# A change to a kernel

A Trainium2 kernel in raw Bass. Each change is traced through the code before it is run; then its result is given, and at the end why.

## The inputs

From the reference program:

~~~python
kernel_name = 'mk_hybrid_d1_jaxref_r4_0a09bd'
~~~

The reference program's inputs, by name, type and shape:

~~~text
L0_attn_a_sequence: float32 [1, 4096, 256]
L0_attn_a_A: float32 [256, 16]
L0_attn_a_W_B: float32 [16, 256]
L0_attn_a_b_B: float32 [16]
L0_attn_a_W_C: float32 [16, 256]
L0_attn_a_b_C: float32 [16]
L0_attn_a_W_Delta: float32 [1, 256]
L0_attn_a_b_Delta: float32 [1]
L0_attn_a_bias_Delta: float32 [1]
L0_attn_b_Wq: float32 [256, 256]
L0_attn_b_bq: float32 [256]
L0_attn_b_Wk: float32 [256, 256]
L0_attn_b_bk: float32 [256]
L0_attn_b_Wv: float32 [256, 256]
L0_attn_b_bv: float32 [256]
L0_attn_b_Wo: float32 [256, 256]
L0_attn_b_bo: float32 [256]
L0_ffn_theta: float32 [256, 256]
L0_ffn_phi: float32 [256, 256]
L0_ffn_theta_noise: float32 [256, 256]
L0_ffn_phi_noise: float32 [256, 256]
~~~

## The kernel

This version passes the check below. Parts that the changes do not touch are left out, as marked.

~~~python
from contextlib import ExitStack
import numpy as np
import concourse.bass as bass
from concourse import mybir
F32 = mybir.dt.float32
BF16 = mybir.dt.bfloat16
ACT = mybir.ActivationFunctionType
ALU = mybir.AluOpType
AXX = mybir.AxisListType.X
P = 128
S = 4096
D = 256
DH = D // P
NT = S // P
TPC = 4
CH = TPC * P
NC = S // CH
NS = 16
CPT = P // NS
NJ = D // CPT
NJH = NJ // DH
SC = 1024
NSC = S // SC
TPS = SC // P
H = 16
DK = D // H
EPS = 1e-5
NPART = 3
Q_SLOTS = (0, 0, 0, 1, 1, 2)
K_SLOTS = (0, 1, 2, 0, 1, 0)
KR = DK * len(Q_SLOTS)
KM = KR + NPART
SCALE = 0.25
QH = S // 2
NKT = S // P
STEPS = 2 * NKT
SB = 3
VW = 32
PBUF = 4
QT = QH // P
MAXU = QT * NC
MAXP = MAXU // 2
LEAD = 20
TURN_AT = 3
SLOTS = MAXP + 1
TWO_PI = 2 * np.pi
C1, C2 = 6.28125, float(np.float32(TWO_PI - 6.28125))
C3 = TWO_PI - C1 - C2
ROUND = 1.5 * 2 ** 23
PI_IN = 3.1415925
class Chain:
    def __init__(self, eng, done, base=0):
        self.eng, self.done, self.base, self.n = eng, done, base, 0
    def link(self, ins):
        ins.then_inc(self.done, 1)
        self.n += 1
        self.eng.wait_ge(self.done, self.base + self.n)
class Mem:
    pass
def make_sems(nc, ctx, stage, names):
    return [ctx.enter_context(nc.semaphore(f"{stage}_{n}")) for n in names.split()]
def looped(eng, n, body):
    with eng.Fori(0, n - 1) as i:
        body(i, True)
    body(n - 1, False)
def later(n):
    return not isinstance(n, int) or n > 0
def ends_apart(eng, n, body):
    body(0, True, False)
    with eng.Fori(1, n - 1) as i:
        body(i, False, False)
    body(n - 1, False, True)
def wait_apart(eng, sem, value, passed):
    eng.wait_ge(sem, value)
    eng.sem_inc(passed, 1)
def layer_stats(nc, mem, tile):
    return nc.vector.bn_stats(mem.six[:, tile, :], mem.x[:, tile, :])
def aggregate_stats(nc, mem, done):
    for t in range(NT):
        last = nc.vector.bn_aggr(mem.mv[:, t, :], mem.six[:, t, :])
    last.then_inc(done, 1)
def norm_tiles(nc, mem, chunk, done):
    for k in range(TPC):
        t = chunk * TPC + k
        last = nc.vector.tensor_scalar(mem.xn[:, k, :], mem.x[:, t, :], mem.mv[:, t, 0:1],
                                       mem.rstd[:, t, 0:1], ALU.subtract, ALU.mult)
    last.then_inc(done, 1)
def transpose_chunk(nc, out, src, ident):
    for h in range(DH):
        for k in range(TPC):
            last = nc.tensor.transpose(out[:, h, k * P:(k + 1) * P], src[:, k, h * P:(h + 1) * P], ident[:])
    return last
def norm_and_project(nc, mem, io):
# ... lines 94 to 162 stand in the diff
                for r in range(4):
# ... lines 164 to 224 stand in the diff
            return ctx.enter_context(nc.sbuf_tensor(name, shape, dt))
        decay = sb("decay", [P, 2, SC], F32)
        w = sb("scan_w", [P, 2, SC], F32)
        u = sb("scan_u", [P, 2, SC], F32)
        st = sb("scan_state", [P, 2, SC], F32)
        hc = sb("scan_hc", [P, 2, SC], F32)
        ysb = sb("scan_y", [P, SC], F32)
        xr = ctx.enter_context(nc.psum_tensor("x_spread", [P, 2, SC], F32))
        yb = ctx.enter_context(nc.psum_tensor("y_sum", [P, SC], F32))
        ty = ctx.enter_context(nc.psum_tensor("y_tokens", [P, TPS, P], F32))
        (xr_ready, w_done, decay_ready, u_done, scan_done, carry_saved, hc_done, y_done, y_copied, y_turned,
         x_added, act_passed, pool_passed) = make_sems(
            nc, ctx, "ss", "xr w decay u scan carry hc y ycopied yturned xadded actpassed poolpassed")
        with nc.Block() as block:
            @block.tensor
            def _(pe):
                def spread_x(c, j, n):
                    pe.wait_ge(w_done, n + 1)
                    for b in range(SC // CH):
                        for part in range(NPART):
                            last = nc.tensor.matmul(
                                xr[:, j % 2, b * CH:(b + 1) * CH], mem.spread[:, j % NJH, :],
                                mem.xp[:, part, j // NJH, bass.ds(c * SC + b * CH, CH)],
                                start=(part == 0), stop=(part == NPART - 1))
                    last.then_inc(xr_ready, 1)
                def turn_y(k):
                    pe.wait_ge(y_copied, k)
                    pe.wait_ge(x_added, k)
                    for t in range(TPS):
                        last = nc.tensor.transpose(ty[:, t, :], ysb[:, t * P:(t + 1) * P], mem.ident[:])
                    last.then_inc(y_turned, 1)
                def chunk(c, first, last_chunk):
                    for j in range(NJ):
                        n, k, jj = c * NJ + j, c * DH + j // NJH, j % NJH
                        if j < NJ - 3:
                            spread_x(c, j + 3, n + 3)
                        elif not last_chunk:
                            spread_x(c + 1, j + 3 - NJ, n + 3)
                        pe.wait_ge(hc_done, n + 3)
                        if jj == 0 and not (first and j == 0):
                            pe.wait_ge(y_copied, k)
                        g, r = jj // 4, jj % 4
                        for b in range(SC // CH):
                            last = nc.tensor.matmul(
                                yb[32 * g:32 * g + 32, b * CH:(b + 1) * CH], mem.gather[:, j, :],
                                hc[:, j % 2, b * CH:(b + 1) * CH], start=(r == 0), stop=(r == 3),
                                tile_position=(0, 32 * g))
                        last.then_inc(y_done, 1)
                        if jj == 2 and not (first and j < NJH):
                            turn_y(k)
                spread_x(0, 0, 0)
                spread_x(0, 1, 1)
                spread_x(0, 2, 2)
                ends_apart(pe, NSC, chunk)
                turn_y(NSC * DH)
            @block.scalar
            def _(act):
                act.sem_inc(scan_done, 2)
                act.sem_inc(y_turned, 1)
                def copy_y(k):
                    act.wait_ge(y_done, k * NJH + 2)
                    act.wait_ge(y_turned, k)
                    nc.scalar.activation(ysb[:], yb[:], ACT.Copy).then_inc(y_copied, 1)
                def chunk(c, first, last_chunk):
                    for j in range(NJ):
                        wait_apart(act, scan_done, c * NJ + j + 1, act_passed)
                        nc.scalar.activation(decay[:, j % 2, :], mem.delta[:, bass.ts(c, SC)], ACT.Exp,
                                             scale=mem.a_scale[:, j:j + 1]).then_inc(decay_ready, 1)
                        if j % NJH == 2 and not (first and j < NJH):
                            copy_y(c * DH + j // NJH)
                ends_apart(act, NSC, chunk)
                copy_y(NSC * DH)
            @block.vector
            def _(dve):
                dve.sem_inc(w_done, 2)
                dve.sem_inc(x_added, 1)
                def add_y(k, tile, half):
                    dve.wait_ge(y_turned, k + 1)
                    xs = mem.x[:, bass.ds(tile, TPS), half * P:(half + 1) * P]
                    nc.vector.tensor_tensor(xs, ty[:], xs, ALU.add).then_inc(x_added, 1)
                def times_b(c, j, n):
                    dve.wait_ge(xr_ready, n + 1)
                    nc.vector.tensor_tensor(w[:, j % 2, :], xr[:, j % 2, :], mem.b_rep[:, bass.ts(c, SC)],
                                            ALU.mult).then_inc(w_done, 1)
                def chunk(c, first, last_chunk):
                    for j in range(NJ):
                        n, b = c * NJ + j, j % 2
                        dve.wait_ge(w_done, n + 3)
                        dve.wait_ge(decay_ready, n + 1)
                        nc.vector.scalar_tensor_tensor(u[:, b, :], decay[:, b, :], -1.0, w[:, b, :], ALU.add,
                                                       ALU.mult).then_inc(u_done, 1)
                        if j < NJ - 1:
                            times_b(c, j + 1, n + 1)
                        elif not last_chunk:
                            times_b(c + 1, 0, n + 1)
                        dve.wait_ge(u_done, n + 1)
                        dve.wait_ge(hc_done, n + 1)
                        dve.wait_ge(carry_saved, n + NJ - 1)
                        nc.vector.tensor_tensor_scan(st[:, b, :], decay[:, b, :], u[:, b, :], mem.carry[:, j:j + 1],
                                                     ALU.mult, ALU.add).then_inc(scan_done, 1)
                        if j % NJH == 4 and not (first and j < NJH):
                            add_y(c * DH + j // NJH, (c - 1) * TPS if j < NJH else c * TPS, 1 if j < NJH else 0)
                times_b(0, 0, 0)
                ends_apart(dve, NSC, chunk)
                add_y(NSC * DH, (NSC - 1) * TPS, 1)
                dve.wait_ge(x_added, NSC * DH + 1)
                for t in range(NT):
                    layer_stats(nc, mem, t)
            @block.gpsimd
            def _(pool):
                pool.sem_inc(carry_saved, NJ)
                pool.sem_inc(hc_done, 2)
                pool.sem_inc(y_done, 2)
                def chunk(c, first, last_chunk):
                    for j in range(NJ):
                        n, b = c * NJ + j, j % 2
                        wait_apart(pool, scan_done, n + 3, pool_passed)
                        nc.gpsimd.tensor_copy(mem.carry[:, j:j + 1], st[:, b, SC - 1:SC]).then_inc(carry_saved, 1)
                        wait_apart(pool, y_done, n + 1, pool_passed)
                        nc.gpsimd.tensor_tensor(hc[:, b, :], st[:, b, :], mem.c_rep[:, bass.ts(c, SC)],
                                                ALU.mult).then_inc(hc_done, 1)
                ends_apart(pool, NSC, chunk)
def ffn_weights(nc, mem, io):
    with ExitStack() as ctx:
        def sb(name, shape, dt):
            return ctx.enter_context(nc.sbuf_tensor(name, shape, dt))
        ang = sb("angle", [P, DH, 2, D], F32)
        noise = sb("angle_noise", [P, DH, 2, D], F32)
        turns = sb("angle_turns", [P, DH, 2, D], F32)
        loaded, step, ready = make_sems(nc, ctx, "fw", "loaded step ready")
        with nc.Block() as block:
            @block.sync
            def _(sp):
                for n, (w, e) in enumerate(((io.theta, io.theta_noise), (io.phi, io.phi_noise))):
                    sp.dma_start(ang[:, :, n, :], w.rearrange("(h p) o -> p h o", p=P)).then_inc(loaded, 16)
                    sp.dma_start(noise[:, :, n, :], e.rearrange("(h p) o -> p h o", p=P)).then_inc(loaded, 16)
            @block.vector
            def _(dve):
                steps = Chain(dve, step)
                dve.wait_ge(loaded, 64)
                steps.link(nc.vector.tensor_tensor(ang[:], ang[:], noise[:], ALU.add))
                steps.link(nc.vector.tensor_scalar(turns[:], ang[:], 1 / TWO_PI, None, ALU.mult))
# ... lines 367 to 377 left out
def ffn(nc, mem, stage, out=None):
    with ExitStack() as ctx:
        def sb(name, shape):
            return ctx.enter_context(nc.sbuf_tensor(f"{stage}_{name}", shape, F32))
        UT = 2
        NU = NT // UT
        xn = sb("xn", [P, 2, UT, D])
        xnt = sb("xnt", [P, 2, DH, UT * P])
        sq = sb("sq", [P, 2, UT, 2, D])
        amp = sb("amp", [P, 2, UT, D])
        std = sb("std", [P, NT, 1])
        tp = ctx.enter_context(nc.psum_tensor(f"{stage}_tp", [P, 2, DH, UT * P], F32))
        ri = ctx.enter_context(nc.psum_tensor(f"{stage}_ri", [P, 2, UT, 2, D], F32))
        (std_ready, rstd_ready, xn_ready, t_ready, xnt_ready, ri_ready, sq_ready, sum_ready, amp_ready, x_ready,
         stats_done, stored, dve_passed) = make_sems(
            nc, ctx, stage, "std rstd xn t xnt ri sq sum amp x stats stored passed")
        with nc.Block() as block:
            @block.scalar
            def _(act):
                act.wait_ge(stats_done, 1)
                nc.scalar.activation(std[:], mem.mv[:, :, 1:2], ACT.Sqrt, bias=mem.eps[:, 0:1]).then_inc(std_ready, 1)
                def copy_turned(u, b):
                    act.wait_ge(t_ready, u + 1)
                    if later(u - 1):
                        act.wait_ge(ri_ready, u - 1)
                    nc.scalar.activation(xnt[:, b], tp[:, b], ACT.Copy).then_inc(xnt_ready, 1)
                def roots(u, b):
# ... lines 405 to 407 left out
                    nc.scalar.activation(amp[:, b], sq[:, b, :, 0, :], ACT.Sqrt).then_inc(amp_ready, 1)
# ... lines 409 to 423 left out
            def _(dve):
                def normalise(u, b):
                    if later(u - 1):
                        dve.wait_ge(t_ready, u - 1)
                    for k in range(UT):
                        t = u * UT + k
                        last = nc.vector.tensor_scalar(xn[:, b, k, :], mem.x[:, t, :], mem.mv[:, t, 0:1],
                                                       mem.rstd[:, t, 0:1], ALU.subtract, ALU.mult)
                    last.then_inc(xn_ready, 1)
                def add_amp(u, b):
                    dve.wait_ge(amp_ready, u + 1)
                    xs = mem.x[:, bass.ts(u, UT), :]
                    nc.vector.tensor_tensor(xs, xs, amp[:, b], ALU.add).then_inc(x_ready, 1)
                def stats(u):
# ... lines 438 to 441 left out
                def pair(i, first, last_pair):
                    for b in range(2):
# ... lines 444 to 449 left out
                        nc.vector.tensor_tensor(sq[:, b, :, 0, :], sq[:, b, :, 0, :], sq[:, b, :, 1, :],
                                                ALU.add).then_inc(sum_ready, 1)
# ... lines 452 to 454 left out
                dve.wait_ge(std_ready, 1)
                nc.vector.reciprocal(mem.rstd[:], std[:]).then_inc(rstd_ready, 1)
                dve.wait_ge(rstd_ready, 1)
# ... lines 458 to 463 left out
            def _(pe):
                def turn(u, b):
                    pe.wait_ge(xn_ready, u + 1)
                    if later(u - 1):
                        pe.wait_ge(xnt_ready, u - 1)
                    for h in range(DH):
                        for k in range(UT):
                            last = nc.tensor.transpose(tp[:, b, h, k * P:(k + 1) * P], xn[:, b, k, h * P:(h + 1) * P],
                                                       mem.ident[:])
                    last.then_inc(t_ready, 1)
                def pair(i, first, last_pair):
                    for b in range(2):
                        u = 2 * i + b
                        pe.wait_ge(xnt_ready, u + 1)
# ... lines 478 to 489 left out
            if out is not None:
                @block.sync
                def _(sp):
                    ov = out.rearrange("a (t p) d -> (a p) t d", p=P)
                    with sp.Fori(0, NC) as i:
                        sp.wait_ge(x_ready, 2 * i + 2)
                        sp.dma_start(ov[:, bass.ts(i, TPC), :], mem.x[:, bass.ts(i, TPC), :]).then_inc(stored, 16)
                    sp.wait_ge(stored, 16 * NC)
def attention_project(nc, mem, io):
    with ExitStack() as ctx:
        def sb(name, shape, dt):
            return ctx.enter_context(nc.sbuf_tensor(name, shape, dt))
        NU = 2 * DH
# ... lines 503 to 508 left out
        xn = sb("ap_xn", [P, 2, TPC, D], F32)
        xnt = sb("ap_xnt", [P, 2, DH, CH], F32)
        std = sb("ap_std", [P, NT, 1], F32)
# ... lines 512 to 514 left out
        rest = sb("roped_rest", [P, NU, CH], F32)
        parts = sb("roped_parts", [P, NU, NPART, CH], BF16)
        tp = ctx.enter_context(nc.psum_tensor("ap_tp", [P, DH, CH], F32))
        vb = ctx.enter_context(nc.psum_tensor("ap_v", [P, TPC, D], F32))
        qb = ctx.enter_context(nc.psum_tensor("ap_qk", [P, NU, CH], F32))
        (loaded, trig_loaded, std_ready, rstd_ready, xn_ready, t_ready, xnt_ready, v_ready, v_read, qk_ready,
         swap_ready, terms, roped_ready, hi_ready, rest_ready, mid_ready, lo_ready, stats_done) = make_sems(
            nc, ctx, "ap", "loaded trig std rstd xn t xnt v vread qk swap terms roped hi rest mid lo stats")
        stored = make_sems(nc, ctx, "ap", "stored0 stored1 stored2 stored3")
        with nc.Block() as block:
            @block.sync
            def _(sp):
                sp.dma_start(w_v[:], io.w_v.rearrange("(h p) o -> p h o", p=P)).then_inc(loaded, 16)
                sp.dma_start(b_v[:], io.b_v).then_inc(loaded, 16)
                for a in range(2):
                    sp.dma_start(w_qk[:, a], io.w_qk[a].rearrange("(h p) o -> p h o", p=P)).then_inc(loaded, 16)
                sp.dma_start(b_qk[:], io.b_qk).then_inc(loaded, 16)
                sp.dma_start(trig[:], io.trig.rearrange("r p t -> p r t")).then_inc(trig_loaded, 16)
                with sp.Fori(0, NC) as i:
                    for n in range(NU):
                        a, h = n // DH, n % DH
                        sp.wait_ge(lo_ready, i * NU + n + 1)
# ... lines 537 to 540 left out
                for s in stored:
                    sp.wait_ge(s, 32 * NC)
            @block.scalar
            def _(act):
                act.wait_ge(stats_done, 1)
                nc.scalar.activation(std[:], mem.mv[:, :, 1:2], ACT.Sqrt, bias=mem.eps[:, 0:1]).then_inc(std_ready, 1)
                def copy_turned(i, b):
                    act.wait_ge(t_ready, i + 1)
                    if later(i - 1):
                        act.wait_ge(qk_ready, (i - 1) * NU)
                    nc.scalar.activation(xnt[:, b], tp[:], ACT.Copy).then_inc(xnt_ready, 1)
                def high(g, n):
                    act.wait_ge(roped_ready, g + 1)
                    if later(g - NU + 1):
                        act.wait_ge(stored[n], (g - n) * (32 // NU))
                    nc.scalar.activation(parts[:, n, 0], roped[:, n], ACT.Copy).then_inc(hi_ready, 1)
                def middle(g, n):
                    act.wait_ge(rest_ready, g + 1)
                    nc.scalar.activation(parts[:, n, 1], rest[:, n], ACT.Copy).then_inc(mid_ready, 1)
                def pair(p, first, last_pair):
                    for b in range(2):
                        i = 2 * p + b
                        for n in range(NU):
# ... lines 564 to 568 left out
                            nc.scalar.activation(swapped[HP:P, n], qb[0:HP, n], ACT.Copy).then_inc(swap_ready, 1)
# ... lines 570 to 581 left out
            def _(pool):
                def what_hi_leaves(g, n):
                    pool.wait_ge(hi_ready, g + 1)
                    if later(g - NU + 1):
                        pool.wait_ge(lo_ready, g - NU + 1)
                    nc.gpsimd.tensor_tensor(rest[:, n], roped[:, n], parts[:, n, 0],
                                            ALU.subtract).then_inc(rest_ready, 1)
                def chunk(i, first, last_chunk):
                    for n in range(NU):
                        g = i * NU + n
                        pool.wait_ge(terms, g + 1)
                        if later(g - NU + 1):
                            pool.wait_ge(rest_ready, g - NU + 1)
                        nc.gpsimd.tensor_tensor(roped[:, n], term[:, n, 0], term[:, n, 1],
                                                ALU.add).then_inc(roped_ready, 1)
                        if later(g):
                            what_hi_leaves(g - 1, (n - 1) % NU)
# ... lines 599 to 601 left out
            def _(dve):
                def normalise(i, b):
                    if later(i - 1):
                        dve.wait_ge(t_ready, i - 1)
                    for k in range(TPC):
                        t = i * TPC + k
                        last = nc.vector.tensor_scalar(xn[:, b, k, :], mem.x[:, t, :], mem.mv[:, t, 0:1],
                                                       mem.rstd[:, t, 0:1], ALU.subtract, ALU.mult)
                    last.then_inc(xn_ready, 1)
                def low(g, n):
                    dve.wait_ge(mid_ready, g + 1)
                    nc.vector.tensor_tensor(parts[:, n, 2], rest[:, n], parts[:, n, 1], ALU.subtract).then_inc(lo_ready, 1)
                def pair(p, first, last_pair):
                    for b in range(2):
# ... lines 616 to 619 left out
                        for k in range(TPC):
                            last = nc.vector.tensor_tensor(mem.v[:, i * TPC + k, :], vb[:, k, :], b_v[:], ALU.add)
                        last.then_inc(v_read, 1)
                        for n in range(NU):
# ... lines 624 to 629 left out
                            nc.vector.scalar_tensor_tensor(term[:, n, 1], swapped[:, n], b_qk[:, 1, a, h:h + 1],
                                                           trig[:, 1, bass.ts(i, CH)], ALU.add,
                                                           ALU.mult).then_inc(terms, 1)
# ... lines 633 to 635 left out
                dve.wait_ge(std_ready, 1)
                nc.vector.reciprocal(mem.rstd[:], std[:]).then_inc(rstd_ready, 1)
                dve.wait_ge(rstd_ready, 1)
                normalise(0, 0)
                normalise(1, 1)
                dve.wait_ge(loaded, 80)
# ... lines 642 to 646 left out
            def _(pe):
                def turn(i, b):
                    pe.wait_ge(xn_ready, i + 1)
                    for h in range(DH):
                        for k in range(TPC):
                            last = nc.tensor.transpose(tp[:, h, k * P:(k + 1) * P], xn[:, b, k, h * P:(h + 1) * P],
                                                       mem.ident[:])
                    last.then_inc(t_ready, 1)
                def pair(p, first, last_pair):
                    for b in range(2):
                        i = 2 * p + b
                        pe.wait_ge(xnt_ready, i + 1)
# ... lines 659 to 678 left out
def attention(nc, mem):
    with ExitStack() as ctx:
        def sb(name, shape, dt):
            return ctx.enter_context(nc.sbuf_tensor(name, shape, dt))
# ... lines 683 to 720 left out
        with nc.Block() as block:
# ... lines 722 to 882 left out
            def _(dve):
# ... lines 884 to 889 left out
                def split_max(h, half):
                    b, cols = 2 * h + half, slice(half * QT, (half + 1) * QT)
                    dve.wait_ge(max_read, pair_slot(h, half, MAXP - 1) + 1)
                    steps = Chain(dve, split_step, b * 4)
# ... lines 894 to 899 left out
                def copy_turned(h, half, last=False):
                    if later(2 * h + half):
                        dve.wait_ge(max_moved, (2 * h + half) * (16 * NPART))
                    dve.wait_ge(max_ready, turn_slot(h, half, last) + 1)
                    copy = nc.vector.tensor_copy(max_rows[:], turned(half, last))
                    copy.then_inc(max_copied, 1)
                    dve.wait_ge(max_copied, 2 * h + half + 1)
                    dve.sem_inc(max_read, 1)
# ... lines 908 to 926 left out
def attention_output(nc, mem, io):
    with ExitStack() as ctx:
        def sb(name, shape, dt):
            return ctx.enter_context(nc.sbuf_tensor(name, shape, dt))
# ... lines 931 to 943 left out
        with nc.Block() as block:
# ... lines 945 to 954 left out
            def _(pool):
# ... lines 956 to 958 left out
                nc.gpsimd.affine_select(out=v, in_=v, compare_op=ALU.not_equal, fill=1.0, base=0,
                                        pattern=[[-NC * H // DH, DH], [-1, NC], [-NC, H // DH], [0, DK]],
                                        channel_multiplier=1).then_inc(one_hot, 1)
# ... lines 962 to 989 left out
            def _(dve):
                def normalise(i):
                    dve.wait_ge(att_loaded[i], 16)
                    dve.wait_ge(rows_ready, i + 1)
                    if i >= 2:
                        dve.wait_ge(o_ready, i - 1)
                    nc.vector.tensor_tensor(att_n[:, i % 2], bc[:, i % 2], att[:, :, i * CH:(i + 1) * CH],
                                            ALU.mult).then_inc(att_ready, 1)
# ... lines 998 to 1010 left out
def hybrid_kernel(nc, io, out):
    with ExitStack() as ctx:
        def sb(name, shape, dt, where=ctx):
            return where.enter_context(nc.sbuf_tensor(name, shape, dt))
        mem = Mem()
        mem.x = sb("x_res", [P, NT, D], F32)
        mem.xn = sb("xn", [P, TPC, D], F32)
        mem.six = sb("bn_six", [P, NT, 6], F32)
        mem.mv = sb("mean_var", [P, NT, 2], F32)
        mem.rstd = sb("rstd", [P, NT, 1], F32)
        mem.ident = sb("ident", [P, P], F32)
        mem.ident_b = sb("ident_b", [P, P], BF16)
        mem.eps = sb("eps", [P, 1], F32)
        mem.w_ffn = sb("w_ffn", [P, DH, 2 * D], F32)
        with ExitStack() as scan:
            mem.xp = sb("x_parts", [P, NPART, DH, S], BF16, scan)
            mem.b_rep = sb("b_rep", [P, S], F32, scan)
            mem.c_rep = sb("c_rep", [P, S], F32, scan)
            mem.delta = sb("delta", [P, S], F32, scan)
            mem.a_scale = sb("a_scale", [P, NJ], F32, scan)
            mem.spread = sb("spread", [P, NJH, P], BF16, scan)
            mem.gather = sb("gather", [P, NJ, 32], F32, scan)
            mem.carry = sb("carry", [P, NJ], F32, scan)
# ... lines 1034 to 1037 left out
        mem.qk_parts = nc.dram_tensor("qk_parts", [2, NPART, 2, D // 2, S], BF16, kind="Internal").ap()
        attn = ExitStack()
        mem.v = sb("v_all", [P, NKT, D], F32, attn)
        attention_project(nc, mem, io)
        mem.att_t = nc.dram_tensor("att_t", [D, S], F32, kind="Internal").ap()
        mem.sums = nc.dram_tensor("att_sums", [H * NC, CH], F32, kind="Internal").ap()
# ... lines 1044 to 1052 left out
def kernel(**inputs):
# ... lines 1054 to 1060 left out
    arrays = {
        "x": a["attn_a_sequence"],
        "a_tiles": a["attn_a_A"].reshape(NJ, P).T,
        "w_bcd": np.stack([by_state(a["attn_a_W_B"]), by_state(a["attn_a_W_C"]),
                           np.tile(a["attn_a_W_Delta"].T, (1, P))], axis=1),
        "bias_bcd": np.stack([np.tile(a["attn_a_b_B"], CPT), np.tile(a["attn_a_b_C"], CPT),
                              np.tile(a["attn_a_b_Delta"], P), np.tile(a["attn_a_bias_Delta"], P)], axis=1),
# ... lines 1068 to 1072 left out
        "w_v": a["attn_b_Wv"], "b_v": np.tile(a["attn_b_bv"], (P, 1)),
        "w_o": a["attn_b_Wo"], "b_o": np.tile(a["attn_b_bo"], (P, 1)),
# ... lines 1075 to 1077 left out
    io = Mem()
    arrays = {f"in_{name}": np.ascontiguousarray(value) for name, value in arrays.items()}
    for name, value in arrays.items():
        io.__dict__[name.removeprefix("in_")] = nc.dram_tensor(name, value.shape, F32, kind="ExternalInput").ap()
# ... lines 1082 to 1085 left out
~~~

## The check

Each version is built for the chip and then run in the instruction-level simulator with its race detector on. The run must end, and the outputs must be finite and agree with the reference within bounds. A version can fail by a data race, a semaphore race, a deadlock, NaN or inf, wrong values, a read of memory that it has not written, or a refusal by the build. The simulator fills memory that was never written with NaN and refuses most reads of bytes that still belong to an earlier tile.

## Change 1, to the kernel above

~~~diff
--- before.py
+++ after.py
@@ -94,69 +94,140 @@
     with ExitStack() as ctx:
         def sb(name, shape, dt):
             return ctx.enter_context(nc.sbuf_tensor(name, shape, dt))
+        NQ = NC // 2
+        QTK = S // NQ
         w_bcd = sb("w_bcd", [P, DH, 3, P], F32)
         bias = sb("bias_bcd", [P, 4], F32)
         recip_a = sb("recip_a", [P, NJ], F32)
         mask = sb("channel_mask", [P, CPT], F32)
-        xnt = sb("np_xnt", [P, DH, CH], F32)
-        rest = sb("np_rest", [P, DH, CH], F32)
-        soft = sb("np_soft", [P, S], F32)
-        std = sb("np_std", [P, NT, 1], F32)
+        xn = sb("np_xn", [P, 2, TPC, D], F32)
+        xnt = sb("np_xnt", [P, 2, DH, CH], F32)
+        rest = sb("np_rest", [P, 2, DH, CH], F32)
+        soft = sb("np_soft", [P, QTK], F32)
+        TPQ = QTK // P
+        six = sb("np_six", [P, TPQ, 6], F32)
+        mv = sb("np_mean_var", [P, TPQ, 2], F32)
+        std = sb("np_std", [P, TPQ, 1], F32)
+        rstd = sb("np_rstd", [P, TPQ, 1], F32)
         tp = ctx.enter_context(nc.psum_tensor("np_tp", [P, DH, CH], F32))
-        pb = ctx.enter_context(nc.psum_tensor("np_proj", [P, 3, CH], F32))
-        (loaded, consts, pool_step, dve_step, stats_done, std_ready, gather_done, xn_ready, t_ready, xnt_ready,
-         hi_ready, rest_ready, mid_ready, lo_ready, proj_ready, proj_read, neg_ready, exp_ready, ln_ready) = make_sems(
-            nc, ctx, "np", "loaded consts poolstep dvestep stats std gather xn t xnt hi rest mid lo proj projread "
-            "neg exp ln")
+        pb = ctx.enter_context(nc.psum_tensor("np_proj", [P, 2, 3, CH], F32))
+        (loaded, x_here, consts, pool_step, dve_step, stats_step, stats_done, std_ready, rstd_ready, xn_ready, t_ready,
+         xnt_ready, hi_ready, rest_ready, mid_ready, lo_ready, proj_ready, proj_read, neg_ready, exp_ready, ln_ready,
+         bias_ready, soft_added, passed) = make_sems(
+            nc, ctx, "np", "loaded xhere consts poolstep dvestep statsstep stats std rstd xn t xnt hi rest mid lo proj "
+            "projread neg exp ln bias softadded passed")
         x_loaded = make_sems(nc, ctx, "np", "x0 x1 x2 x3")
         with nc.Block() as block:
             @block.sync
             def _(sp):
                 xv = io.x.rearrange("a (t p) d -> (a p) t d", p=P)
-                for q in range(4):
+                for q in range(NQ):
                     sp.dma_start(mem.x[:, 8 * q:8 * q + 8, :], xv[:, 8 * q:8 * q + 8, :]).then_inc(x_loaded[q], 16)
-                sp.dma_start(w_bcd[:], io.w_bcd.rearrange("(h p) j c -> p h j c", p=P)).then_inc(loaded, 16)
-                sp.dma_start(bias[:], io.bias_bcd).then_inc(loaded, 16)
-                sp.dma_start(mem.a_scale[:], io.a_tiles).then_inc(loaded, 16)
+                    if q == 0:
+                        sp.dma_start(w_bcd[:], io.w_bcd.rearrange("(h p) j c -> p h j c", p=P)).then_inc(loaded, 16)
+                        sp.dma_start(bias[:], io.bias_bcd).then_inc(loaded, 16)
+                        sp.dma_start(mem.a_scale[:], io.a_tiles).then_inc(loaded, 16)
+                for q in range(NQ):
+                    sp.wait_ge(x_loaded[q], 16)
+                    sp.sem_inc(x_here, 1)
             @block.gpsimd
             def _(pool):
                 steps = Chain(pool, pool_step)
+                steps.link(nc.gpsimd.memset(mem.eps[:], EPS))
                 steps.link(nc.gpsimd.memset(mem.ident[:], 0.0))
                 steps.link(nc.gpsimd.affine_select(
                     out=mem.ident[:], in_=mem.ident[:], compare_op=ALU.not_equal, fill=1.0, base=0,
                     pattern=[[-1, P]], channel_multiplier=1))
-                steps.link(nc.gpsimd.tensor_copy(mem.ident_b[:], mem.ident[:]))
-                steps.link(nc.gpsimd.memset(mem.spread[:], 0.0))
-                v = mem.spread[:].rearrange("p j (a n) -> p j a n", n=NS)
-                steps.link(nc.gpsimd.affine_select(
-                    out=v, in_=v, compare_op=ALU.not_equal, fill=1.0, base=0,
-                    pattern=[[-CPT, NJH], [-1, CPT], [0, NS]], channel_multiplier=1))
+                pool.sem_inc(consts, 1)
                 steps.link(nc.gpsimd.memset(mask[:], 1.0))
                 steps.link(nc.gpsimd.affine_select(out=mask[:], in_=mask[:], compare_op=ALU.is_ge, fill=0.0, base=0,
                                                    pattern=[[-NS, CPT]], channel_multiplier=1))
                 steps.link(nc.gpsimd.affine_select(out=mask[:], in_=mask[:], compare_op=ALU.is_ge, fill=0.0,
                                                    base=NS - 1, pattern=[[NS, CPT]], channel_multiplier=-1))
                 steps.link(nc.gpsimd.memset(mem.gather[:], 0.0))
-                steps.link(nc.gpsimd.memset(mem.carry[:], 0.0))
-                nc.gpsimd.memset(mem.eps[:], EPS).then_inc(consts, 1)
-                with pool.Fori(0, NC) as i:
+                pool.sem_inc(consts, 1)
+                def what_hi_leaves(i, b):
                     pool.wait_ge(hi_ready, i + 1)
-                    nc.gpsimd.tensor_tensor(rest[:], xnt[:], mem.xp[:, 0, :, bass.ts(i, CH)],
+                    if later(i - 1):
+                        pool.wait_ge(lo_ready, i - 1)
+                    nc.gpsimd.tensor_tensor(rest[:, b], xnt[:, b], mem.xp[:, 0, :, bass.ts(i, CH)],
                                             ALU.subtract).then_inc(rest_ready, 1)
+                def quarter(p, first, last_quarter):
+                    for b in range(2):
+                        what_hi_leaves(2 * p + b, b)
+                    if first:
+                        steps.link(nc.gpsimd.tensor_copy(mem.ident_b[:], mem.ident[:]))
+                        steps.link(nc.gpsimd.memset(mem.spread[:], 0.0))
+                        v = mem.spread[:].rearrange("p j (a n) -> p j a n", n=NS)
+                        steps.link(nc.gpsimd.affine_select(
+                            out=v, in_=v, compare_op=ALU.not_equal, fill=1.0, base=0,
+                            pattern=[[-CPT, NJH], [-1, CPT], [0, NS]], channel_multiplier=1))
+                        steps.link(nc.gpsimd.memset(mem.carry[:], 0.0))
+                ends_apart(pool, NQ, quarter)
             @block.vector
             def _(dve):
+                def quarter_stats(q):
+                    dve.wait_ge(x_here, q + 1)
+                    if later(q):
+                        dve.wait_ge(stats_done, q)
+                    for k in range(TPQ):
+                        last = nc.vector.bn_stats(six[:, k, :], mem.x[:, TPQ * q + k, :])
+                    last.then_inc(stats_step, 1)
+                    wait_apart(dve, stats_step, q + 1, passed)
+                    if later(q):
+                        dve.wait_ge(xn_ready, 2 * q)
+                    for k in range(TPQ):
+                        last = nc.vector.bn_aggr(mv[:, k, :], six[:, k, :])
+                    last.then_inc(stats_done, 1)
+                def reciprocals(q):
+                    dve.wait_ge(std_ready, q + 1)
+                    nc.vector.reciprocal(rstd[:], std[:]).then_inc(rstd_ready, 1)
+                    wait_apart(dve, rstd_ready, q + 1, passed)
+                def normalise(i, b):
+                    if later(i - 1):
+                        dve.wait_ge(t_ready, i - 1)
+                    for k in range(TPC):
+                        n = b * TPC + k
+                        last = nc.vector.tensor_scalar(xn[:, b, k, :], mem.x[:, i * TPC + k, :], mv[:, n, 0:1],
+                                                       rstd[:, n, 0:1], ALU.subtract, ALU.mult)
+                    last.then_inc(xn_ready, 1)
+                def low(i, b):
+                    dve.wait_ge(mid_ready, i + 1)
+                    nc.vector.tensor_tensor(mem.xp[:, 2, :, bass.ts(i, CH)], rest[:, b],
+                                            mem.xp[:, 1, :, bass.ts(i, CH)], ALU.subtract).then_inc(lo_ready, 1)
+                def minus_abs(q):
+                    dve.wait_ge(proj_read, 2 * q + 2)
+                    if later(q):
+                        dve.wait_ge(soft_added, q)
+                    z = mem.delta[:, bass.ts(q, QTK)]
+                    nc.vector.scalar_tensor_tensor(soft[:], z, -1.0, z, ALU.mult, ALU.min).then_inc(neg_ready, 1)
+                def softplus(q):
+                    dve.wait_ge(ln_ready, q + 1)
+                    z = mem.delta[:, bass.ts(q, QTK)]
+                    nc.vector.scalar_tensor_tensor(z, z, 0.0, soft[:], ALU.max, ALU.add).then_inc(soft_added, 1)
+                def quarter(p, first, last_quarter):
+                    if not last_quarter:
+                        quarter_stats(p + 1)
+                    if not first:
+                        low(2 * p - 1, 1)
+                    if not last_quarter:
+                        reciprocals(p + 1)
+                        normalise(2 * p + 2, 0)
+                    if not first:
+                        minus_abs(p - 1)
+                    low(2 * p, 0)
+                    if not last_quarter:
+                        normalise(2 * p + 3, 1)
+                    if not first:
+                        softplus(p - 1)
+                quarter_stats(0)
+                reciprocals(0)
+                normalise(0, 0)
+                normalise(1, 1)
                 steps = Chain(dve, dve_step)
-                for q in range(4):
-                    dve.wait_ge(x_loaded[q], 16)
-                    for t in range(8 * q, 8 * q + 8):
-                        last = layer_stats(nc, mem, t)
-                steps.link(last)
-                aggregate_stats(nc, mem, stats_done)
-                dve.wait_ge(std_ready, 1)
-                steps.link(nc.vector.reciprocal(mem.rstd[:], std[:]))
-                norm_tiles(nc, mem, 0, xn_ready)
                 dve.wait_ge(loaded, 48)
-                dve.wait_ge(consts, 1)
+                nc.vector.tensor_tensor(bias[:, 2:3], bias[:, 2:3], bias[:, 3:4], ALU.add).then_inc(bias_ready, 1)
+                dve.wait_ge(consts, 2)
                 steps.link(nc.vector.reciprocal(recip_a[:], mem.a_scale[:]))
                 g = mem.gather[:].rearrange("p (g r) c -> p g r c", r=4)
                 ra = recip_a[:].rearrange("p (g r) -> p g r", r=4)
@@ -164,61 +235,85 @@
                     steps.link(nc.vector.tensor_tensor(
                         g[:, :, r, CPT * r:CPT * r + CPT], mask[:].unsqueeze(1).to_broadcast([P, NJ // 4, CPT]),
                         ra[:, :, r].unsqueeze(2).to_broadcast([P, NJ // 4, CPT]), ALU.mult))
-                steps.link(nc.vector.tensor_tensor(bias[:, 2:3], bias[:, 2:3], bias[:, 3:4], ALU.add))
-                def chunk(i, more):
-                    dve.wait_ge(t_ready, i + 1)
-                    if more:
-                        norm_tiles(nc, mem, i + 1, xn_ready)
-                    dve.wait_ge(mid_ready, i + 1)
-                    nc.vector.tensor_tensor(mem.xp[:, 2, :, bass.ts(i, CH)], rest[:], mem.xp[:, 1, :, bass.ts(i, CH)],
-                                            ALU.subtract).then_inc(lo_ready, 1)
-                    dve.wait_ge(proj_ready, i + 1)
-                    for n, dst in enumerate((mem.b_rep, mem.c_rep, mem.delta)):
-                        last = nc.vector.tensor_scalar(dst[:, bass.ts(i, CH)], pb[:, n, :], bias[:, n:n + 1], None,
-                                                       ALU.add)
-                    last.then_inc(proj_read, 1)
-                looped(dve, NC, chunk)
-                dve.wait_ge(proj_read, NC)
-                nc.vector.scalar_tensor_tensor(soft[:], mem.delta[:], -1.0, mem.delta[:], ALU.mult,
-                                               ALU.min).then_inc(neg_ready, 1)
-                dve.wait_ge(ln_ready, 1)
-                steps.link(nc.vector.scalar_tensor_tensor(mem.delta[:], mem.delta[:], 0.0, soft[:], ALU.max, ALU.add))
+                ends_apart(dve, NQ, quarter)
+                low(NC - 1, 1)
+                minus_abs(NQ - 1)
+                softplus(NQ - 1)
             @block.scalar
             def _(act):
-                act.wait_ge(stats_done, 1)
+                def deviations(q):
+                    act.wait_ge(stats_done, q + 1)
+                    nc.scalar.activation(std[:], mv[:, :, 1:2], ACT.Sqrt, bias=mem.eps[:, 0:1]).then_inc(std_ready, 1)
+                def copy_turned(i, b):
+                    act.wait_ge(t_ready, i + 1)
+                    if later(i - 1):
+                        act.wait_ge(proj_ready, i - 1)
+                        act.wait_ge(rest_ready, i - 1)
+                    nc.scalar.activation(xnt[:, b], tp[:], ACT.Copy).then_inc(xnt_ready, 1)
+                def high(i, b):
+                    act.wait_ge(xnt_ready, i + 1)
+                    nc.scalar.activation(mem.xp[:, 0, :, bass.ts(i, CH)], xnt[:, b], ACT.Copy).then_inc(hi_ready, 1)
+                def middle(i, b):
+                    act.wait_ge(rest_ready, i + 1)
+                    nc.scalar.activation(mem.xp[:, 1, :, bass.ts(i, CH)], rest[:, b], ACT.Copy).then_inc(mid_ready, 1)
+                def outputs(i, b):
+                    act.wait_ge(proj_ready, i + 1)
+                    for n, dst in enumerate((mem.b_rep, mem.c_rep, mem.delta)):
+                        last = nc.scalar.activation(dst[:, bass.ts(i, CH)], pb[:, b, n, :], ACT.Identity,
+                                                    bias=bias[:, n:n + 1])
+                    last.then_inc(proj_read, 1)
+                def log_exp(q):
+                    act.wait_ge(neg_ready, q + 1)
+                    nc.scalar.activation(soft[:], soft[:], ACT.Exp).then_inc(exp_ready, 1)
+                    act.wait_ge(exp_ready, q + 1)
+                    nc.scalar.activation(soft[:], soft[:], ACT.Ln, bias=1.0).then_inc(ln_ready, 1)
+                def quarter(p, first, last_quarter):
+                    for b in range(2):
+                        i = 2 * p + b
+                        if not (last_quarter and b == 1):
+                            copy_turned(i + 1, 1 - b)
+                        high(i, b)
+                        if not (first and b == 0):
+                            middle(i - 1, 1 - b)
+                            outputs(i - 1, 1 - b)
+                        if b == 0 and not last_quarter:
+                            deviations(p + 1)
+                        if b == 1 and not first:
+                            log_exp(p - 1)
                 act.wait_ge(consts, 1)
-                nc.scalar.activation(std[:], mem.mv[:, :, 1:2], ACT.Sqrt, bias=mem.eps[:, 0:1]).then_inc(std_ready, 1)
-                act.sem_inc(lo_ready, 1)
-                with act.Fori(0, NC) as i:
-                    act.wait_ge(t_ready, i + 1)
-                    act.wait_ge(lo_ready, i + 1)
-                    nc.scalar.activation(xnt[:], tp[:], ACT.Copy).then_inc(xnt_ready, 1)
-                    act.wait_ge(xnt_ready, i + 1)
-                    nc.scalar.activation(mem.xp[:, 0, :, bass.ts(i, CH)], xnt[:], ACT.Copy).then_inc(hi_ready, 1)
-                    act.wait_ge(rest_ready, i + 1)
-                    nc.scalar.activation(mem.xp[:, 1, :, bass.ts(i, CH)], rest[:], ACT.Copy).then_inc(mid_ready, 1)
-                act.wait_ge(neg_ready, 1)
-                nc.scalar.activation(soft[:], soft[:], ACT.Exp).then_inc(exp_ready, 1)
-                act.wait_ge(exp_ready, 1)
-                nc.scalar.activation(soft[:], soft[:], ACT.Ln, bias=1.0).then_inc(ln_ready, 1)
+                deviations(0)
+                copy_turned(0, 0)
+                act.wait_ge(bias_ready, 1)
+                ends_apart(act, NQ, quarter)
+                middle(NC - 1, 1)
+                outputs(NC - 1, 1)
+                log_exp(NQ - 1)
             @block.tensor
             def _(pe):
+                def turn(i, b):
+                    pe.wait_ge(xn_ready, i + 1)
+                    for h in range(DH):
+                        for k in range(TPC):
+                            last = nc.tensor.transpose(tp[:, h, k * P:(k + 1) * P], xn[:, b, k, h * P:(h + 1) * P],
+                                                       mem.ident[:])
+                    last.then_inc(t_ready, 1)
+                def quarter(p, first, last_quarter):
+                    for b in range(2):
+                        i = 2 * p + b
+                        pe.wait_ge(xnt_ready, i + 1)
+                        if not (last_quarter and b == 1):
+                            turn(i + 1, 1 - b)
+                        if later(i - 1):
+                            pe.wait_ge(proj_read, i - 1)
+                        for n in range(3):
+                            for h in range(DH):
+                                last = nc.tensor.matmul(pb[:, b, n, :], w_bcd[:, h, n, :], xnt[:, b, h, :],
+                                                        start=(h == 0), stop=(h == DH - 1))
+                        last.then_inc(proj_ready, 1)
                 pe.wait_ge(consts, 1)
                 pe.wait_ge(loaded, 48)
-                pe.wait_ge(xn_ready, 1)
-                transpose_chunk(nc, tp, mem.xn, mem.ident).then_inc(t_ready, 1)
-                def chunk(i, more):
-                    pe.wait_ge(xnt_ready, i + 1)
-                    for n in range(3):
-                        for h in range(DH):
-                            last = nc.tensor.matmul(pb[:, n, :], w_bcd[:, h, n, :], xnt[:, h, :],
-                                                    start=(h == 0), stop=(h == DH - 1))
-                    last.then_inc(proj_ready, 1)
-                    if more:
-                        pe.wait_ge(xn_ready, i + 2)
-                        pe.wait_ge(proj_read, i + 1)
-                        transpose_chunk(nc, tp, mem.xn, mem.ident).then_inc(t_ready, 1)
-                looped(pe, NC, chunk)
+                turn(0, 0)
+                ends_apart(pe, NQ, quarter)
 def selective_scan(nc, mem):
     with ExitStack() as ctx:
         def sb(name, shape, dt):
~~~

### Trace

1. The hunks in order.
 - Allocations: `xn`, `xnt` and `rest` get two buffers, `soft` shrinks to [P,1024], `six/mv/std/rstd` become local for 8 tiles, and `pb` doubles.
 - Semaphores: `x_here`, `stats_step`, `rstd_ready`, `bias_ready`, `soft_added` and `passed` are added, while `gather_done` goes.
 - sync: the weight loads move behind quarter 0, and `x_here` is raised per quarter.
 - gpsimd: `eps` comes first, `consts` is raised twice, `rest` alternates, and `spread`, `carry` and `ident_b` move into the first quarter.
 - vector: statistics, normalise, low part and softplus run per quarter.
 - scalar: it takes the bias-add out of PSUM, with lagged stages.
 - tensor: `turn(i+1)` precedes the matmuls of chunk i.

2. Space. `tp` is 2*512*4 = 4 KiB, 2 banks. `pb` is 2*3*512*4 = 12 KiB, 6 banks. That is exactly 8, each matmul output being one 2 KiB bank. In SBUF, three 8 KiB pairs plus 4 KiB replace 24 KiB, so growth is about 4 KiB. Persistent tensors plus scan tensors come to roughly 146 KiB, giving under 180 KiB for this stage. The later scan stage adds 44 KiB to the same base, so this stage is not the tightest.

3. Constants. Is `eps` written before `deviations(0)`? `steps.link(nc.gpsimd.memset(mem.eps[:], EPS))` is waited on before `pool.sem_inc(consts, 1)`, and scalar does `act.wait_ge(consts, 1)`. The identity is likewise linked before that increment, and tensor waits on the same value. `gather` and `mask` are linked before the second increment, and vector waits for `consts` 2. `bias` is loaded under `loaded` 48, the total of all three DMAs, so no partial count can satisfy it. The column sum raises `bias_ready`, which scalar awaits before any `outputs`.

4. Statistics, q=0..3. `quarter_stats(1)` waits `x_here` 2, `stats_done` 1 (the old `six` has been read), then `stats_step` 2 before aggregation, and `xn_ready` 2 before overwriting `mv` (chunks 0 and 1 normalised). Could scalar still be reading `mv` for quarter 0? `reciprocals(0)` already waited `std_ready` 1. `std` for q=1 is written after `stats_done` 2, which follows `rstd_ready` 1 on vector. `rstd` is overwritten after `xn_ready` 2. The q=3 case gives `xn_ready` 6, from chunks 4 and 5, issued in quarter 1. All four local buffers are ordered.

5. `xn`. `normalise(i,b)` waits `t_ready` i-1, so `turn(i-2)` has read that buffer: chunk 2 waits 1, chunk 7 waits 6. Chunks 0 and 1 are first writes. `n = b*TPC+k` selects tiles 0-3 or 4-7 of the quarter, matching i=2q+b.

6. `tp` and `xnt`. `turn(i+1)` runs after `xnt_ready` i+1, meaning `copy_turned(i)` has emptied `tp`. `copy_turned(i)` overwrites `xnt[b]` after `proj_ready` i-1 and `rest_ready` i-1, so both the matmuls and gpsimd have read chunk i-2. The scalar reader `high(i-2)` precedes that `rest_ready` through `hi_ready`. At i=2 the waits are 1 and 1; at i=7 they are 6 and 6.

7. `rest`. gpsimd waits `lo_ready` i-1, which follows `mid_ready` i-1, so both readers of chunk i-2 are done. `low` writes `xp` part 2 after `mid_ready` i+1; part 1 is its input.

8. `pb` banks. Matmuls of chunk i write `pb[b]` after `proj_read` i-1, so `outputs(i-2)` has finished. Can scalar read while tensor writes the same bank? `outputs(i)` waits `proj_ready` i+1, and the next writer of that half waits for it. The other half occupies different banks, and `tp` is separate. The Trainium skill's PSUM page makes colliding bank-and-quadrant access an error; no pair here meets. `outputs` uses `ACT.Identity` with a [P,1] bias, and reading PSUM is allowed for scalar.

9. `soft` and `delta`. `minus_abs(q)` waits `proj_read` 2q+2, so both chunks of the quarter are written, and `soft_added` q, so the old `soft` has been consumed. Exp and Ln follow `neg_ready` and `exp_ready`; `softplus` follows `ln_ready` q+1. Quarters of `delta` are disjoint from what scalar writes next.

10. Is there a cycle? Middle quarter p=1.
 - Vector: stats(2) needs `xn_ready` 4, already issued. low(1) needs middle(1), which scalar issues after copy_turned(3) and high(2).
 - copy_turned(3) needs turn(3), so normalise(3), issued in quarter 0; it also needs `proj_ready` 2 and `rest_ready` 2. Matmul(1) sits behind turn(2), whose normalise(2) was in quarter 0.
 - what_hi_leaves(1) needs high(1), and `lo_ready` is not required at i=1.
 - reciprocals(2) needs deviations(2), after outputs(1), which needs `proj_ready` 2: met.
 - normalise(4) needs `t_ready` 3. Tensor's turn(4) waits for it, then matmul(3).
 - minus_abs(0) needs `proj_read` 2, from outputs(1): met.
 - low(2) needs middle(2), behind copy_turned(4), which needs normalise(4), issued earlier on vector; what_hi_leaves(2) needs `lo_ready` 1, from quarter 0.
 - normalise(5) needs `t_ready` 4. softplus(0) needs log_exp(0), behind outputs(2), whose matmul(2) follows turn(3). No cycle.

11. Ends. In quarter 0, low(0) waits middle(0), behind copy_turned(2), fed by normalise(2) earlier in the same body; deviations(1) needs stats(1), also earlier. In quarter 3, low(5), minus_abs(2), low(6), softplus(2) run; then low(7) takes `mid_ready` 8 from the trailing middle(7), minus_abs(3) takes `proj_read` 8, softplus(3) takes `ln_ready` 4. Tensor's chunk 7 needs `proj_read` 6, from outputs(5) in scalar's quarter 3. Counts agree.

12. Removed waits. The old final softplus was linked; now `softplus(NQ - 1)` ends the vector block without its own wait, and `mem.delta` is read by scalar in the next block. Does anything order it? The `nc.Block()` boundary must. In the passing scan, the last `layer_stats` also end without a wait, though their reader's code is only partly printed. This remains the one dependence on block-exit behaviour; the Trainium skill does not say. `mem.mv` and `mem.rstd` are no longer written here. In `ffn` and `attention_project`, `mem.rstd` is recomputed in print and `mem.mv` is read behind each stage's own `stats_done`, with that aggregation left out.

13. Semaphore values. Each counter has one incrementing engine with sequential increments; `loaded` is awaited only at its full total; each `x_loaded[q]` has one DMA. The moved gpsimd links run only when `first` is true, outside the Fori, so the Chain count is static. `2*p+b` indices in `bass.ts` and waits also occur in `attention_project`.

14. Weighing: every rotated buffer closes on a named wait and no cycle appears. The riskiest new access is the overwrite of `xnt[b]` while two other engines may read it, closed by `act.wait_ge(proj_ready, i - 1)` and `act.wait_ge(rest_ready, i - 1)`. The remaining doubt is the block boundary after the last softplus. The forecast is a pass.

Verdict before the run: it passes the check (chance of passing: 80 in 100).

### Result

The version passed the check.

## Why change 1 passed

A near version failed with a data race:

~~~text
RaceCondition: Single-core race (core 0)
WRITE(np_soft) without proper synchronization with prior op READ(np_soft) which is DVE instruction #115, but this WRITE is only synchronized with DVE instructions through #114.
[cut]
~~~

From that version to this one (the hunks that bear on the fault; 2 others are left out):

~~~diff
--- before.py
+++ after.py
@@ -105,12 +105,16 @@
         rest = sb("np_rest", [P, 2, DH, CH], F32)
         soft = sb("np_soft", [P, QTK], F32)
-        std = sb("np_std", [P, NT, 1], F32)
+        TPQ = QTK // P
+        six = sb("np_six", [P, TPQ, 6], F32)
+        mv = sb("np_mean_var", [P, TPQ, 2], F32)
+        std = sb("np_std", [P, TPQ, 1], F32)
+        rstd = sb("np_rstd", [P, TPQ, 1], F32)
         tp = ctx.enter_context(nc.psum_tensor("np_tp", [P, DH, CH], F32))
         pb = ctx.enter_context(nc.psum_tensor("np_proj", [P, 2, 3, CH], F32))
         (loaded, x_here, consts, pool_step, dve_step, stats_step, stats_done, std_ready, rstd_ready, xn_ready, t_ready,
          xnt_ready, hi_ready, rest_ready, mid_ready, lo_ready, proj_ready, proj_read, neg_ready, exp_ready, ln_ready,
-         bias_ready) = make_sems(
+         bias_ready, soft_added, passed) = make_sems(
             nc, ctx, "np", "loaded xhere consts poolstep dvestep statsstep stats std rstd xn t xnt hi rest mid lo proj "
-            "projread neg exp ln bias")
+            "projread neg exp ln bias softadded passed")
         x_loaded = make_sems(nc, ctx, "np", "x0 x1 x2 x3")
         with nc.Block() as block:
@@ -190,4 +198,6 @@
                 def minus_abs(q):
                     dve.wait_ge(proj_read, 2 * q + 2)
+                    if later(q):
+                        dve.wait_ge(soft_added, q)
                     z = mem.delta[:, bass.ts(q, QTK)]
                     nc.vector.scalar_tensor_tensor(soft[:], z, -1.0, z, ALU.mult, ALU.min).then_inc(neg_ready, 1)
@@ -195,5 +205,5 @@
                     dve.wait_ge(ln_ready, q + 1)
                     z = mem.delta[:, bass.ts(q, QTK)]
-                    nc.vector.scalar_tensor_tensor(z, z, 0.0, soft[:], ALU.max, ALU.add)
+                    nc.vector.scalar_tensor_tensor(z, z, 0.0, soft[:], ALU.max, ALU.add).then_inc(soft_added, 1)
                 def quarter(p, first, last_quarter):
                     if not last_quarter:
~~~

The easiest place to break was `soft`, shrunk to one [P, QTK] buffer that every quarter reuses. `softplus(q)` reads it on the Vector engine, and `minus_abs(q + 1)` overwrites it on the same engine. The passing version gives that read its own completion count, `.then_inc(soft_added, 1)`, and `minus_abs` waits `dve.wait_ge(soft_added, q)`: for q=1 it waits 1, which only `softplus(0)` can supply, and for q=3 it waits 3.

The near version had neither line. Its `softplus` ended without an increment, and no count that the Vector engine had waited for before the reported write showed that read complete. The message says this: the WRITE of `np_soft` is synchronized with DVE instructions through #114, while the READ is DVE #115, likely the `softplus` read, with the next `minus_abs` as the writer. A wait on another engine's count, such as `low`'s on `mid_ready`, covers only the vector instructions that the count depends on, and those need not include this read.

The rule comes from the message: queue order on the Vector engine does not count as order; between two such conflicting accesses there must be a wait that covers the earlier one's completion or an explicit drain. The same diff also adds quarter-sized local `six`, `mv` and `rstd`, cuts `std` to the same size and adds the semaphore `passed`, and two hunks are left out; the printed message does not test those.

On a chip. No chip run of this version is shown, and a pass in the simulator leaves that open.

The trace in hindsight. Step 9 decided it: `soft_added` q, "so the old `soft` has been consumed", is the line whose absence failed nearby. Steps 4 to 8 close the other rotated buffers with waits that match the code. Step 5, "`normalise(i,b)` waits `t_ready` i-1, so `turn(i-2)` has read that buffer", gives the right counts (2 waits 1, 7 waits 6) and stands; step 13's "Each counter has one incrementing engine" also holds. One step is false: 12 calls the last softplus "the one dependence on block-exit behaviour", but scalar reads the last quarter of `mem.delta` only at `c` = 3 of the scan, behind `scan_done` counts that later vector instructions raise. Step 12 also rested on a partly printed aggregation; the pass settles that for the simulator. Step 14 named `xnt[b]` as riskiest; it is closed, but the near run failed at `soft`.

To carry over. When a full-length scratch buffer becomes one quarter-sized buffer reused each trip, check that the next writer comes behind a wait that covers its last reader's completion, or behind an explicit drain, even when both run on the same engine.
